# One-tile expert chunks moved to a plain fp32 up-projection, with W1 packed into the expert row and the copy and semaphore steps of the chunk pipeline adapted

A Trainium2 kernel in raw Bass, reviewed for correctness before it was run.

## The reference

~~~python
import numpy as np
import jax
import jax.numpy as jnp
def _softmax(x, axis=-1):
    return jax.nn.softmax(x, axis=axis)
def _gelu(x):
    return jax.nn.gelu(x, approximate=True)
def _silu(x):
    return jax.nn.silu(x)
def _sigmoid(x):
    return jax.nn.sigmoid(x)
def _layernorm(x, axis=-1, eps=1e-05):
    m = jnp.mean(x, axis=axis, keepdims=True)
    v = jnp.var(x, axis=axis, keepdims=True)
    return (x - m) / jnp.sqrt(v + eps)
def _scatter_add(tgt, idx, src, axis=0):
    return tgt.at[idx].add(src)
def _segment_sum(src, seg, n):
    return jax.ops.segment_sum(src, seg, n)
kernel_name = 'mk_adj_ffn_d1_adj_r2_c822c0'
def setup_inputs(seed: int=0):
    np.random.seed(seed)
    _w = jnp.asarray
    def _rec_inputs():
        import jax
        import jax.numpy as jnp
        _gk = jax.random.key(seed)
        x = 7.22e-05 + 1 * jax.random.normal(jax.random.fold_in(_gk, 1), (128, 128, 128), jnp.float32)
        _a = jax.random.bernoulli(jax.random.fold_in(_gk, 2), 0.0625, (128, 128, 128))
        _a = jnp.logical_or(_a, jnp.swapaxes(_a, -1, -2))
        _a = jnp.logical_or(_a, jnp.eye(128, dtype=bool))
        _af = _a.astype(jnp.float32)
        _af = _af * jax.random.uniform(jax.random.fold_in(_gk, 3), (128, 128, 128), jnp.float32, 0.05, 1)
        adj = _af
        return (x, adj)
    x, adj = _rec_inputs()
    def _L0_gnn_setup():
        import jax, jax.numpy as jnp
        import numpy as np
        B, K, H = (32, 512, 128)
        LN_EPS = 1e-05
        def layer_norm(x, gamma, beta):
            mu = jnp.mean(x, axis=-1, keepdims=True)
            var = jnp.mean(jnp.square(x - mu), axis=-1, keepdims=True)
            return (x - mu) * jax.lax.rsqrt(var + LN_EPS) * gamma + beta
        key = jax.random.key(seed)
        k1, k2, k3, k4 = jax.random.split(key, 4)
        x = jax.random.normal(k1, (B, K, H), dtype=jnp.float32)
        adj = jax.random.uniform(k2, (B, K, K), dtype=jnp.float32)
        s = 1.0 / np.sqrt(H)
        W_rel = jax.random.normal(k3, (H, H), dtype=jnp.float32) * s
        b_rel = jnp.zeros((H,), dtype=jnp.float32)
        W_root = jax.random.normal(k4, (H, H), dtype=jnp.float32) * s
        ln_gamma = jnp.ones((H,), dtype=jnp.float32)
        ln_beta = jnp.zeros((H,), dtype=jnp.float32)
        return {'x': x, 'adj': adj, 'W_rel': W_rel, 'b_rel': b_rel, 'W_root': W_root, 'ln_gamma': ln_gamma, 'ln_beta': ln_beta}
    _L0_gnn_all = _L0_gnn_setup()
    _L0_gnn_in = {k: v for k, v in _L0_gnn_all.items() if k in ('W_rel', 'b_rel', 'W_root', 'ln_gamma', 'ln_beta')}
    del _L0_gnn_all
    def _L0_ffn_setup():
        import jax, jax.numpy as jnp
        import numpy as np
        B, S, D, E, H, K = (4, 2048, 128, 8, 256, 2)
        key = jax.random.key(seed)
        ks = jax.random.split(key, 6)
        x = jax.random.normal(ks[0], (B, S, D), jnp.float32)
        Wg = jax.random.normal(ks[1], (D, E), jnp.float32) * 0.02
        bg = jnp.zeros((E,), jnp.float32)
        W1 = jax.random.normal(ks[2], (E, D, H), jnp.float32) * 0.02
        b1 = jnp.zeros((E, H), jnp.float32)
        W2 = jax.random.normal(ks[3], (E, H, D), jnp.float32) * 0.02
        b2 = jnp.zeros((E, D), jnp.float32)
        return {'x': x, 'Wg': Wg, 'bg': bg, 'W1': W1, 'b1': b1, 'W2': W2, 'b2': b2}
    _L0_ffn_all = _L0_ffn_setup()
    _L0_ffn_in = {k: v for k, v in _L0_ffn_all.items() if k in ('Wg', 'bg', 'W1', 'b1', 'W2', 'b2')}
    del _L0_ffn_all
    return {'x': x, 'adj': adj, 'L0_gnn_W_rel': _L0_gnn_in['W_rel'], 'L0_gnn_b_rel': _L0_gnn_in['b_rel'], 'L0_gnn_W_root': _L0_gnn_in['W_root'], 'L0_gnn_ln_gamma': _L0_gnn_in['ln_gamma'], 'L0_gnn_ln_beta': _L0_gnn_in['ln_beta'], 'L0_ffn_Wg': _L0_ffn_in['Wg'], 'L0_ffn_bg': _L0_ffn_in['bg'], 'L0_ffn_W1': _L0_ffn_in['W1'], 'L0_ffn_b1': _L0_ffn_in['b1'], 'L0_ffn_W2': _L0_ffn_in['W2'], 'L0_ffn_b2': _L0_ffn_in['b2']}
def reference(x, adj, L0_gnn_W_rel, L0_gnn_b_rel, L0_gnn_W_root, L0_gnn_ln_gamma, L0_gnn_ln_beta, L0_ffn_Wg, L0_ffn_bg, L0_ffn_W1, L0_ffn_b1, L0_ffn_W2, L0_ffn_b2):
    import jax
    import jax.numpy as jnp
    def _L0_gnn_ref(x, adj, W_rel, b_rel, W_root, ln_gamma, ln_beta):
        import jax, jax.numpy as jnp
        import numpy as np
        B, K, H = (32, 512, 128)
        LN_EPS = 1e-05
        def layer_norm(x, gamma, beta):
            mu = jnp.mean(x, axis=-1, keepdims=True)
            var = jnp.mean(jnp.square(x - mu), axis=-1, keepdims=True)
            return (x - mu) * jax.lax.rsqrt(var + LN_EPS) * gamma + beta
        h = layer_norm(x, ln_gamma, ln_beta)
        agg = jnp.einsum('bij,bjh->bih', adj, h)
        conv = jnp.einsum('bkh,ho->bko', agg, W_rel) + b_rel + jnp.einsum('bkh,ho->bko', h, W_root)
        return x + jax.nn.relu(conv)
    def _L0_ffn_ref(x, Wg, bg, W1, b1, W2, b2):
        import jax, jax.numpy as jnp
        import numpy as np
        B, S, D, E, H, K = (4, 2048, 128, 8, 256, 2)
        Bv, Sv, Dv = x.shape
        gate_scores = x @ Wg + bg
        _, idx = jax.lax.top_k(gate_scores, K)
        mask = jax.nn.one_hot(idx, E, dtype=x.dtype).sum(axis=-2)
        xf = x.reshape(-1, Dv)
        mf = mask.reshape(-1, E)
        h = jax.nn.gelu(jnp.einsum('td,edh->teh', xf, W1) + b1[None], approximate=False)
        y = jnp.einsum('teh,ehd->ted', h, W2) + b2[None]
        out = jnp.einsum('ted,te->td', y, mf)
        return out.reshape(Bv, Sv, Dv)
    x = x + _L0_gnn_ref(_layernorm(x, axis=-1), adj, L0_gnn_W_rel, L0_gnn_b_rel, L0_gnn_W_root, L0_gnn_ln_gamma, L0_gnn_ln_beta)
    x = x + _L0_ffn_ref(_layernorm(x, axis=-1), L0_ffn_Wg, L0_ffn_bg, L0_ffn_W1, L0_ffn_b1, L0_ffn_W2, L0_ffn_b2)
    return x
_drawn_inputs = setup_inputs
def setup_inputs(seed=0):
    import zlib
    import numpy as np
    out = dict(_drawn_inputs(seed))
    spreads = {'L0_gnn_b_rel': (0.0, 0.299),
     'L0_gnn_ln_gamma': (1.0, 0.2),
     'L0_gnn_ln_beta': (0.0, 0.1),
     'L0_ffn_bg': (0.0, 0.1),
     'L0_ffn_b1': (0.0, 0.8),
     'L0_ffn_b2': (0.0, 0.1)}
    factors = {'L0_ffn_W1': 2.962}
    for name, (base, spread) in spreads.items():
        noise = np.random.default_rng([zlib.crc32(name.encode()), seed]).standard_normal(out[name].shape)
        drawn = base * np.exp(spread * noise) if base else spread * noise
        out[name] = jnp.asarray(drawn.astype(out[name].dtype))
    for name, factor in factors.items():
        out[name] = (out[name] * factor).astype(out[name].dtype)
    return out
~~~

## The kernel before

This version passed the check below.

Parts that the change does not touch are left out, as marked.

~~~python
from contextlib import ExitStack
import numpy as np
import concourse.bass as bass
from concourse import mybir
F32 = mybir.dt.float32
F32R = mybir.dt.float32r
BF16 = mybir.dt.bfloat16
U32 = mybir.dt.uint32
I32 = mybir.dt.int32
ALU = mybir.AluOpType
ACT = mybir.ActivationFunctionType
AX = mybir.AxisListType
P = 128
GRAPHS = 128
TOKENS = GRAPHS * P
UB = 4
UNITS = GRAPHS // UB
A_DEEP = 8
A_LOOPS = UNITS // A_DEEP
LOADS = 4
E = 8
HID = 256
HT = HID // P
EPS = 1e-5
PAIRS = [(a, b) for a in range(E) for b in range(a + 1, E)]
NG = len(PAIRS)
CJ = 2
C = CJ * P
REGION = C + TOKENS
HALVES = (TOKENS - NG) // P + NG
NARROW = NG + 1
WIDE = (HALVES - NARROW + 1) // 2
CHUNKS = WIDE + NARROW
BUFS = 4
C_DEEP = 3 * BUFS
C_LOOPS = NARROW // BUFS
LATE = C_DEEP * (C_LOOPS + 1) - CHUNKS
ROW = 132
ID, MEAN, VAR, RSTD = P, P + 1, P + 2, P + 3
PACK = HT * P + HT
BIG = 1e38
T_IDENT = 0
T_TRI = T_IDENT + P
T_W = T_TRI + P
T_CODE = T_W + E
T_BASE = T_CODE + NG
T_VALS = T_BASE + NG
T_PAIR = T_VALS + 5 * NG
T_SINGLE = T_PAIR + 1
T_SIZE = T_SINGLE + 1
T_ROW = T_SIZE + 1
T_COLS = T_ROW + CJ + 1
def tiles(k, q):
    return 1 if q % 3 == 1 and (not isinstance(k, int) or k > 0 or q >= C_DEEP - BUFS) else CJ
NARROW_CHUNKS = slice(C_DEEP - 2 - LATE, CHUNKS, 3)
def constants():
# ... lines 57 to 65 left out
    narrow = np.zeros(P, bool)
    narrow[NARROW_CHUNKS] = True
    assert narrow.sum() == NARROW == C_DEEP // 3 * C_LOOPS + 1 and 2 * WIDE + NARROW >= HALVES
    t[:, T_PAIR] = np.where(narrow, -1, np.cumsum(~narrow) - 1)
    t[:, T_SINGLE] = np.where(narrow, np.cumsum(narrow) - 1, -1)
    t[CHUNKS:, T_PAIR] = -1
    t[:, T_SIZE] = np.where(narrow, P, C)
    t[:, T_ROW:T_ROW + CJ] = CJ * np.arange(P)[:, None] + np.arange(CJ)
    t[:, T_ROW + CJ] = np.arange(P)
    ids = (np.arange(P)[:, None] + P * np.arange(GRAPHS)[None, :]).astype(np.uint32)
    pad = np.zeros((P, CJ * ROW), np.uint32)
    pad[:, ID::ROW] = TOKENS
    return t, ids, pad
def back(k, q, d, deep):
    return (k, q - d) if q >= d else (k - 1, q - d + deep)
def exists(k, q, d, deep, n):
    return not isinstance(k, int) or 0 <= deep * k + q - d < n
def unit(k, q, d=0):
    return exists(k, q, d, A_DEEP, UNITS)
def number(k, q):
    return C_DEEP * k + q - LATE
def chunk(k, q, d=0):
    return exists(k, q, LATE + d, C_DEEP, CHUNKS)
def scattered(k, q):
    if isinstance(k, int) and k == 0:
        return 16 * sum(tiles(0, i) for i in range(LATE + q % BUFS, q, BUFS))
    first = sum(tiles(0, i) for i in range(LATE + q % BUFS, C_DEEP, BUFS))
    body = sum(tiles(1, i) for i in range(0, C_DEEP, BUFS))
    return 16 * (first + body * (k - 1) + sum(tiles(1, i) for i in range(q % BUFS, q, BUFS)))
def build(nc, x, adj, W_rel, b_rel, W_root, gamma, beta, Wg, bg, W1, b1, W2, b2, table, ids, pad, out):
    rows_dram = nc.dram_tensor("rows_by_group", [NG * REGION, ROW], F32, kind="Internal").ap()
    with ExitStack() as ctx:
        def sb(name, shape, dt=F32):
            return ctx.enter_context(nc.sbuf_tensor(name, shape, dt))
        def sem(name):
            return ctx.enter_context(nc.semaphore(name))
        def sems(name, n):
            return [sem(f"{name}{i}") for i in range(n)]
        tab = sb("tab", [P, T_COLS])
        ident = tab[:, T_IDENT:T_IDENT + P]
        tok_ids = sb("tok_ids", [P, GRAPHS], U32)
        pad_rows = sb("pad_rows", [P, CJ * ROW], U32)
        tri = sb("tri", [P, P], BF16)
        tri_rest = sb("tri_rest", [P, P], BF16)
# ... lines 110 to 112 left out
        base_row = sb("base_row", [1, 2 * UB, NG])
        w_in = sb("w_in", [P, 2, P])
        w_gam = sb("w_gam", [P, 2, P])
        center = sb("center", [P, P])
        gam = sb("gam", [P, 1])
        bet = sb("bet", [P, 1])
        bet_mat = sb("bet_mat", [P, P])
        brel_b = sb("brel_b", [P, P])
        const_b = sb("const_b", [P, 2, P])
        part = sb("part", [P, 2, P])
        const_hml = sb("const_hml", [P, 3, 2, P], BF16)
        const_k = sb("const_k", [P, 2, P], BF16)
        wg_in = sb("wg_in", [P, E])
        wg = sb("wg", [P, E])
        bgb = sb("bgb", [P, E])
        w1_in = sb("w1_in", [P, E, HID])
        w1_hl = sb("w1_hl", [P, E, 2, HID], F32R)
        experts = sb("experts", [P, E, PACK])
        b2b = sb("b2b", [P, E, P])
        b2_pair = sb("b2_pair", [P, NG, P])
        xin = sb("xin", [P, LOADS, UB, P])
        ain = sb("ain", [P, LOADS, UB, P])
        st1 = sb("st1", [P, 2, UB, 6])
        mv1 = sb("mv1", [P, 2, UB, 2])
        var1 = sb("var1", [P, 2, 2, UB])
        std1 = sb("std1", [P, 2, 2, UB])
        rstd1 = sb("rstd1", [P, 4, 2, UB])
        xr_scale = sb("xr_scale", [P, 4, UB])
        bias = sb("bias", [P, 4, 2, UB])
        st2 = sb("st2", [P, 2, UB, 6])
        var2 = sb("var2", [P, 2, UB])
# ... lines 144 to 152 left out
        PB = 2 * UB
# ... lines 154 to 187 left out
        last_at = sb("last_at", [P, NG])
        near = sb("near", [P, NG])
        picked = sb("picked", [P, 5, NG])
        chunk_cols = sb("chunk_cols", [P, 5], I32)
        repeated = sb("repeated", [P, P])
        drop = sb("drop", [P, P, CJ])
        chunk_tab = sb("chunk_tab", [1, CHUNKS * 4], I32)
        rows = sb("rows", [P, BUFS, CJ, ROW])
        rows_u = rows[:, :, :, :].bitcast(U32)
        row_ids = sb("row_ids", [P, BUFS, CJ], U32)
        out_ids = sb("out_ids", [P, BUFS, CJ], U32)
        w1buf = sb("w1buf", [P, BUFS, 2, 2, HID], F32R)
        wbuf = sb("wbuf", [P, BUFS, 2, PACK])
        xs = sb("xs", [P, 2, CJ, P])
        xsT = sb("xsT", [P, 2, 2, C], F32R)
        xb = sb("xb", [P, BUFS, CJ, P])
        gT = sb("gT", [P, 2, 2, HT, C])
        ob = sb("ob", [P, BUFS, CJ, P])
        bank = [ctx.enter_context(nc.psum_tensor(f"bank{i}", [P, 512], F32)) for i in range(8)]
        def four(b):
            return b[:, :].rearrange("p (b c) -> p b c", b=UB)
        ps_a, ps_z, ps_x1, ps_p = four(bank[0]), four(bank[1]), four(bank[3]), four(bank[4])
        ps_c = [four(bank[2]), four(bank[5])]
        ps_g = bank[6][:, 0:PB * E].rearrange("p (b e) -> p b e", b=PB)
        ps_r = bank[7][:, 0:PB * NG].rearrange("p (b g) -> p b g", b=PB)
        ps_cb = bank[5][:, 0:2 * P].rearrange("p (w c) -> p w c", w=2)
        ps_wg = bank[6][:, 0:E]
        ps_xs = [bank[0][:, 0:C], bank[7][:, 0:C]]
        ps_h = [[bank[1 + 2 * t + s][:, :].rearrange("p (k c) -> p k c", k=HT) for s in range(2)] for t in range(2)]
        ps_y = [bank[5 + t][:, 0:C].rearrange("p (j c) -> p j c", j=CJ) for t in range(2)]
        s_tab = sem("tables_in")
        s_small = sem("small_weights_in")
        s_exp = sem("experts_in")
        s_pad = sem("padding_rows_out")
        s_ready = sem("constants_built")
# ... lines 223 to 225 left out
        s_ids_in = sem("token_ids_and_padding_rows_in")
        s_b2 = sem("b2_pairs_and_w1_parts_step")
        s_x = sems("x_in", LOADS)
        s_adj = sems("adj_in", LOADS)
# ... lines 230 to 266 left out
        s_rows = sems("rows_in", BUFS)
        s_w = sem("weights_copied")
        s_xs = sem("chunk_normed")
        s_xb = sem("rows_used")
        s_ids = sem("ids_taken")
        s_w2 = sem("second_weights_copied")
        s_psxs = sem("chunk_xT_in_psum")
        s_xsT = sem("chunk_xT_high_part_ready")
        s_xsL = sem("chunk_xT_low_part_ready")
        s_h = sem("hidden_in_psum")
        s_gel = sem("gelu_ready")
        s_y = sem("y_in_psum")
# ... lines 279 to 282 left out
        SMALL = 7
        EXPERT_LOADS = 2 + 2 * HT
        block = ctx.enter_context(nc.Block())
        @block.sync
        def _(sp):
            sp.dma_start(tab[:, :], table).then_inc(s_tab, 16)
            def load(k, q):
                m, n = q % LOADS, A_DEEP * k + q
                if unit(k, q, LOADS):
                    sp.wait_ge(s_xr, n + 1 - LOADS)
                    sp.wait_ge(s_xr_last, n + 1 - LOADS)
                    sp.wait_ge(s_psa, n + 1 - LOADS)
                sp.dma_start(xin[:, m], x[bass.ds(UB * A_DEEP * k + UB * q, UB)].rearrange("b p c -> p b c"))\
                    .then_inc(s_x[m], 16)
                sp.dma_start(ain[:, m], adj[bass.ds(UB * A_DEEP * k + UB * q, UB)].rearrange("b p c -> p b c"))\
                    .then_inc(s_adj[m], 16)
            for q in range(LOADS):
                load(0, q)
            sp.dma_start(b2b[:, :, :], b2[None, :, :].to_broadcast([P, E, P])).then_inc(s_exp, 16)
            sp.dma_start(w1_in[:, :, :], W1.rearrange("e d h -> d e h")).then_inc(s_exp, 16)
            for k in range(HT):
                sp.dma_start(experts[:, :, k * P:(k + 1) * P],
                             W2[:, k * P:(k + 1) * P, :].rearrange("e h d -> h e d")).then_inc(s_exp, 16)
                sp.dma_start(experts[:, :, HT * P + k], b1[:, k * P:(k + 1) * P].rearrange("e h -> h e"),
                             allow_slow_non_contiguous=True).then_inc(s_exp, 16)
            sp.dma_start(pad_rows[:, :], pad).then_inc(s_ids_in, 16)
            sp.dma_start(tok_ids[:, :], ids).then_inc(s_ids_in, 16)
            sp.wait_ge(s_ids_in, 32)
            padding = rows_dram.bitcast(U32).rearrange("(g r) c -> g r c", g=NG)[:, 0:C, :]\
                .rearrange("g (p j) c -> p g (j c)", j=CJ)
            some = NG // (A_DEEP - LOADS)
            for q in range(LOADS, A_DEEP):
                load(0, q)
                g = some * (q - LOADS)
                sp.dma_start(padding[:, g:g + some], pad_rows[:, None, :].to_broadcast([P, some, CJ * ROW]))\
                    .then_inc(s_pad, 16)
            with sp.Fori(1, A_LOOPS) as k:
                for q in range(A_DEEP):
                    load(k, q)
            sp.wait_ge(s_tbd, 1)
            sp.dma_start(chunk_tab[0:1, :].rearrange("o (c v) -> o c v", v=4), chunk_cols[0:CHUNKS, 0:4])\
                .then_inc(s_tbm, 16)
            sp.wait_ge(s_tbm, 16)
            sp.wait_ge(s_pad, 16 * (A_DEEP - LOADS))
            for q in range(A_DEEP):
                sp.wait_ge(s_scat[q], 16 * UB * A_LOOPS)
            def load_rows(k, q):
                n, m, size = number(k, q), q % BUFS, tiles(k, q) * P
                if chunk(k, q, BUFS):
                    sp.wait_ge(s_xb, n + 1 - BUFS)
                first = sp.value_load(chunk_tab[0:1, bass.ds(4 * n, 1)], min_val=0, max_val=NG * REGION - size)
                sp.dma_start(rows[:, m, 0:tiles(k, q)],
                             rows_dram[bass.ds(first, size)].rearrange("(p j) c -> p j c", j=tiles(k, q)))\
                    .then_inc(s_rows[m], 16)
            for q in range(LATE, C_DEEP):
                load_rows(0, q)
            with sp.Fori(1, C_LOOPS + 1) as k:
                for q in range(C_DEEP):
                    load_rows(k, q)
            for m in range(BUFS):
                sp.wait_ge(s_out[m], scattered(C_LOOPS + 1, m))
        @block.gpsimd
        def _(pool):
            pool.memset(ones[:, :], 1.0).then_inc(s_ready, 1)
            pool.memset(ones_row[:, :], 1.0).then_inc(s_ready, 1)
            pool.memset(ones_f[:, :], 1.0).then_inc(s_ready, 1)
            pool.memset(zero_g[:, :], 0.0).then_inc(s_ready, 1)
            pool.wait_ge(s_exp, 16 * EXPERT_LOADS)
            g = 0
            for a in range(E - 1):
                n = E - 1 - a
                pool.tensor_tensor(b2_pair[:, g:g + n], b2b[:, a:a + 1].to_broadcast([P, n, P]), b2b[:, a + 1:E],
                                   ALU.add)
                g += n
            pool.tensor_copy(w1_hl[:, :, 0], w1_in[:, :, :]).then_inc(s_b2, 1)
            pool.wait_ge(s_b2, 1)
            pool.tensor_tensor(w1_hl[:, :, 1], w1_in[:, :, :], w1_hl[:, :, 0].bitcast(F32), ALU.subtract)\
                .then_inc(s_b2, 1)
            pool.wait_ge(s_ids_in, 32)
            def scatter(k, q):
                n, pair = A_DEEP * k + q, A_DEEP // 2 * k + q // 2
                if unit(k, q, A_DEEP):
                    pool.wait_ge(s_scat[q], 16 * UB * k)
                pool.sem_inc(s_turn_pool, 1)
                pool.tensor_copy(row_u[:, q, :, ID], tok_ids[:, bass.ds(UB * A_DEEP * k + UB * q, UB)])\
                    .then_inc(s_rid, 1)
                pool.wait_ge(s_rid, n + 1)
                pool.wait_ge(s_pos, pair + 1)
                pool.sem_inc(s_turn_pool, 1)
                for b in range(UB):
                    g = UB * (q % 2) + b
                    pool.indirect_dma_start(rows_dram,
                                            bass.IndirectOffsetOnAxis(ap=pos[:, q // 2, g:g + 1], axis=0),
                                            row[:, q, b], None).then_inc(s_scat[q], 16)
            for q in range(A_DEEP):
                scatter(0, q)
            with pool.Fori(1, A_LOOPS) as k:
                for q in range(A_DEEP):
                    scatter(k, q)
            def scatter_out(k, q):
                m = q % BUFS
                pool.wait_ge(s_ob, number(k, q) + 1)
                pool.sem_inc(s_turn_pool, 1)
                for j in range(tiles(k, q)):
                    pool.indirect_dma_start(out, bass.IndirectOffsetOnAxis(ap=out_ids[:, m, j:j + 1], axis=0),
                                            ob[:, m, j], None, bounds_check=TOKENS - 1, oob_is_err=False)\
                        .then_inc(s_out[m], 16)
            for q in range(LATE, C_DEEP):
                scatter_out(0, q)
            with pool.Fori(1, C_LOOPS + 1) as k:
                for q in range(C_DEEP):
                    scatter_out(k, q)
        @block.scalar
        def _(act):
# ... lines 397 to 403 left out
            def adj_transposed(k, q):
                n, t = A_DEEP * k + q, q % 2
                act.wait_ge(s_psa, n + 1)
                if unit(k, q, 2):
                    act.wait_ge(s_conv, n - 1)
                act.activation(aT[:, t], ps_a, ACT.Copy).then_inc(s_aT, 1)
            def products_copied(k, q):
                n, t = A_DEEP * k + q, q % 2
                act.wait_ge(s_pspr, n + 1)
                if unit(k, q, 2):
                    act.wait_ge(s_conv, n - 1)
                act.activation(pr[:, t], ps_p, ACT.Copy).then_inc(s_pr, 1)
            def normed(k, q):
                n, t = A_DEEP * k + q, q % 2
# ... lines 418 to 420 left out
                for b in range(UB):
                    last = act.activation(z[:, t, b], xin[:, q % LOADS, b], ACT.Identity,
                                          bias=bias[:, q % 4, 1, b:b + 1], scale=rstd1[:, q % 4, 1, b:b + 1])
                last.then_inc(s_z, 1)
            def z_transposed(k, q):
                n, t = A_DEEP * k + q, q % 2
                act.wait_ge(s_psz, n + 1)
                if unit(k, q, 2):
                    act.wait_ge(s_conv, n - 1)
                act.activation(zT[:, t], ps_z, ACT.Copy).then_inc(s_zT, 1)
            def x1_transposed(k, q):
                n, t = A_DEEP * k + q, q % 2
                act.wait_ge(s_psx1, n + 1)
                if unit(k, q, 2):
                    act.wait_ge(s_gate, n - 1)
                act.activation(x1T[:, t], ps_x1, ACT.Copy).then_inc(s_x1T, 1)
            def residual(k, q):
                n, t = A_DEEP * k + q, q % 2
                if unit(k, q, 2):
                    act.wait_ge(s_x1, n - 1)
                for b in range(UB - 1):
                    last = act.activation(xr[:, t, b], xin[:, q % LOADS, b], ACT.Identity,
                                          bias=bias[:, q % 4, 0, b:b + 1], scale=xr_scale[:, q % 4, b:b + 1])
                last.then_inc(s_xr, 1)
            def stds1(k, q):
# ... lines 446 to 463 left out
                    if unit(k, q, 1):
                        z_transposed(*back(k, q, 1, A_DEEP))
                    if unit(k, q):
                        stds1(k, q)
                    if unit(k, q, 2):
                        residual(*back(k, q, 2, A_DEEP))
            slots(0)
            with act.Fori(1, A_LOOPS) as k:
                slots(k)
            slots(A_LOOPS)
            def second_weights(k, q):
                n, m = number(k, q), q % BUFS
                if chunk(k, q, BUFS):
                    act.wait_ge(s_y, n + 1 - BUFS)
                e = act.value_load(chunk_tab[0:1, bass.ds(4 * n + 2, 1)], min_val=0, max_val=E - 1)
                act.activation(w1buf[:, m, 1], w1_hl[:, bass.ds(e, 1)].rearrange("p o w c -> p (o w) c"), ACT.Copy)
                act.activation(wbuf[:, m, 1], experts[:, bass.ds(e, 1)].rearrange("p o c -> p (o c)"), ACT.Copy)\
                    .then_inc(s_w2, 1)
            def chunk_xT(k, q):
                n, t, size = number(k, q), q % 2, tiles(k, q) * P
                act.wait_ge(s_psxs, n + 1)
                if chunk(k, q, 2):
                    act.wait_ge(s_h, n - 1)
                act.activation(xsT[:, t, 0, 0:size], ps_xs[t][:, 0:size], ACT.Copy).then_inc(s_xsT, 1)
            def gelus(k, q):
                n, t, m, size = number(k, q), q % 2, q % BUFS, tiles(k, q) * P
                act.wait_ge(s_w, n + 1)
                act.wait_ge(s_h, n + 1)
                if chunk(k, q, 2):
                    act.wait_ge(s_y, n - 1)
                for s in range(2):
                    for h in range(HT):
                        last = act.activation(gT[:, t, s, h, 0:size], ps_h[t][s][:, h, 0:size], ACT.Gelu,
                                              bias=wbuf[:, m, s, HT * P + h:HT * P + h + 1])
                last.then_inc(s_gel, 1)
            def chunk_slots(k):
                for q in range(C_DEEP):
                    if chunk(k, q):
                        second_weights(k, q)
                        chunk_xT(k, q)
                    if chunk(k, q, 1):
                        gelus(*back(k, q, 1, C_DEEP))
            act.activation(gelu_warm[:, :], zero_g[:, 0:1], ACT.Gelu)
            act.wait_ge(s_tbm, 16)
            act.wait_ge(s_exp, 16 * EXPERT_LOADS)
            act.wait_ge(s_b2, 2)
            chunk_slots(0)
            with act.Fori(1, C_LOOPS + 1) as k:
                chunk_slots(k)
            chunk_slots(C_LOOPS + 1)
        @block.vector
        def _(dve):
# ... lines 516 to 527 left out
            def fold_constants():
# ... lines 529 to 534 left out
                dve.wait_ge(s_const, 4)
                dve.tensor_tensor(part[:, :, :], const_b[:, :, :], const_hml[:, 0], ALU.subtract).then_inc(s_const, 1)
                dve.wait_ge(s_const, 5)
                dve.tensor_copy(const_hml[:, 1], part[:, :, :]).then_inc(s_const, 1)
                dve.wait_ge(s_const, 6)
                dve.tensor_tensor(part[:, :, :], part[:, :, :], const_hml[:, 1], ALU.subtract).then_inc(s_const, 1)
                dve.wait_ge(s_const, 7)
                dve.tensor_copy(const_hml[:, 2], part[:, :, :]).then_inc(s_const, 1)
# ... lines 543 to 587 left out
            def last_residual(k, q):
                m, b = q % 4, UB - 1
                dve.wait_ge(s_coef, A_DEEP * k + q + 1)
                dve.tensor_scalar(xr[:, q % 2, b], xin[:, q % LOADS, b], xr_scale[:, m, b:b + 1],
                                  bias[:, m, 0, b:b + 1], ALU.mult, ALU.add).then_inc(s_xr_last, 1)
            def stats2(k, q, b):
                if b == 0:
# ... lines 595 to 611 left out
            TOP_STEPS = 12
# ... lines 613 to 733 left out
            STEPS = 0
# ... lines 735 to 743 left out
            dve.wait_ge(s_cnt, UNITS // 2)
            step(dve.tensor_tensor(cnt[:, :], ps_r[:, 0], base, ALU.subtract))
            step(dve.tensor_scalar(cnt_up[:, :], cnt[:, :], float(P - 1), None, ALU.add))
            dve.tensor_scalar(halves_i[:, 0], cnt_up[:, :], C.bit_length() - 1, None, ALU.logical_shift_right)
# ... lines 748 to 752 left out
            step(last)
            dve.tensor_tensor(c_beg[:, :, :], c_end[:, :, :], halves[:, :, :], ALU.subtract)
            step(dve.tensor_scalar(over[:, :], narrow_no, c_end[:, 1, NG - 1:NG], None, ALU.subtract))
            dve.tensor_scalar(is_over[:, :], over[:, :], 0.0, None, ALU.is_ge)
            step(dve.tensor_scalar(over_i[:, :], over[:, :], 0.0, None, ALU.max))
# ... lines 758 to 765 left out
            for w, no in ((0, pair_no[:, :]), (1, narrow_no)):
                dve.tensor_scalar(in_beg[:, w], c_beg[:, w], no, None, ALU.is_le)
                dve.tensor_scalar(in_end[:, w], c_end[:, w], no, None, ALU.is_gt)
            dve.tensor_scalar(at_both[:, 0], c_beg[:, 0], pair_at[:, :], -float(C), ALU.subtract, ALU.mult)
            dve.tensor_scalar(at_both[:, 1], halves[:, 0], float(C), None, ALU.mult)
            step(dve.tensor_scalar(last_at[:, :], cnt[:, :], tab[:, T_SIZE:T_SIZE + 1], None, ALU.subtract))
            step(dve.tensor_tensor(in_both[:, :, :], in_beg[:, :, :], in_end[:, :, :], ALU.mult))
            dve.tensor_tensor(in_g[:, :], in_both[:, 0], in_both[:, 1], ALU.add)
            step(dve.tensor_tensor(at_both[:, :, :], at_both[:, :, :], in_both[:, :, :], ALU.mult))
            step(dve.tensor_tensor(at[:, :], at_both[:, 0], at_both[:, 1], ALU.add))
            step(dve.tensor_tensor(near[:, :], at[:, :], last_at[:, :], ALU.min))
            dve.tensor_tensor(vals[:, 4], at[:, :], near[:, :], ALU.subtract)
            step(dve.tensor_tensor(vals[:, 0], near[:, :], base, ALU.add))
            step(dve.tensor_tensor(picked[:, :, :], vals, in_g[:, None, :].to_broadcast([P, 5, NG]), ALU.mult))
# ... lines 780 to 783 left out
            dve.wait_ge(s_repb, 1)
            dve.tensor_tensor(drop[:, :, :], tab[:, None, T_ROW:T_ROW + CJ].to_broadcast([P, P, CJ]),
                              bank[0][:, 0:P, None].to_broadcast([P, P, CJ]), ALU.is_lt).then_inc(s_rep, 1)
            dve.wait_ge(s_rep, 2)
            dve.tensor_tensor(drop[:, NARROW_CHUNKS, 0],
                              tab[:, T_ROW + CJ:T_ROW + CJ + 1].to_broadcast([P, NARROW]),
                              bank[0][:, NARROW_CHUNKS], ALU.is_lt).then_inc(s_rep, 1)
            dve.wait_ge(s_rep, 3)
            dve.tensor_scalar(drop[:, :, :], drop[:, :, :], float(TOKENS), None, ALU.mult).then_inc(s_rep, 1)
            dve.wait_ge(s_rep, 4)
            dve.wait_ge(s_tbm, 16)
            dve.wait_ge(s_b2, 2)
            def value(n, v, top):
                return dve.value_load(chunk_tab[0:1, bass.ds(4 * n + v, 1)], min_val=0, max_val=top)
            def prepare(k, q, e, g):
                n, t, m, nt = number(k, q), q % 2, q % BUFS, tiles(k, q)
                if chunk(k, q, BUFS):
                    dve.wait_ge(s_y, n + 1 - BUFS)
                dve.tensor_copy(w1buf[:, m, 0], w1_hl[:, bass.ds(e, 1)].rearrange("p o w c -> p (o w) c"))
                dve.tensor_copy(wbuf[:, m, 0], experts[:, bass.ds(e, 1)].rearrange("p o c -> p (o c)"))\
                    .then_inc(s_w, 1)
                dve.wait_ge(s_rows[m], 16 * (C_DEEP // BUFS * k + q // BUFS + 1 - LATE // BUFS))
                if chunk(k, q, 2):
                    dve.wait_ge(s_psxs, n - 1)
                for j in range(nt):
                    last = dve.tensor_scalar(xs[:, t, j], rows[:, m, j, 0:P], rows[:, m, j, MEAN:MEAN + 1],
                                             rows[:, m, j, RSTD:RSTD + 1], ALU.subtract, ALU.mult)
                last.then_inc(s_xs, 1)
                if chunk(k, q, BUFS):
                    dve.wait_ge(s_ob, n + 1 - BUFS)
                dve.tensor_tensor(row_ids[:, m, 0:nt], rows_u[:, m, 0:nt, ID],
                                  drop[:, bass.ds(n, 1), 0:nt].rearrange("p o j -> p (o j)"), ALU.add)\
                    .then_inc(s_ids, 1)
                dve.tensor_tensor(xb[:, m, 0:nt], rows[:, m, 0:nt, 0:P],
                                  b2_pair[:, bass.ds(g, 1)].to_broadcast([P, nt, P]), ALU.add).then_inc(s_xb, 1)
            def low_part(k, q):
                n, t, size = number(k, q), q % 2, tiles(k, q) * P
                dve.wait_ge(s_xsT, n + 1)
                dve.tensor_tensor(xsT[:, t, 1, 0:size], ps_xs[t][:, 0:size], xsT[:, t, 0, 0:size].bitcast(F32),
                                  ALU.subtract).then_inc(s_xsL, 1)
            def finish(k, q):
                n, t, m, nt = number(k, q), q % 2, q % BUFS, tiles(k, q)
                dve.wait_ge(s_y, n + 1)
                if chunk(k, q, BUFS):
                    dve.wait_ge(s_out[m], scattered(k, q))
                dve.wait_ge(s_ids, n + 1)
                dve.tensor_copy(out_ids[:, m, 0:nt], row_ids[:, m, 0:nt])
                dve.wait_ge(s_xb, n + 1)
                dve.tensor_tensor(ob[:, m, 0:nt], ps_y[t][:, 0:nt], xb[:, m, 0:nt], ALU.add).then_inc(s_ob, 1)
            def chunk_slots(k):
                for q in range(C_DEEP):
                    if chunk(k, q):
                        e, g = value(number(k, q), 1, E - 1), value(number(k, q), 3, NG - 1)
                    if chunk(k, q, 4):
                        finish(*back(k, q, 4, C_DEEP))
                    if chunk(k, q):
                        prepare(k, q, e, g)
                    if chunk(k, q, 1):
                        low_part(*back(k, q, 1, C_DEEP))
            chunk_slots(0)
# ... lines 844 to 847 left out
        def _(pe):
# ... lines 849 to 864 left out
            def products(k, q):
# ... lines 866 to 869 left out
                else:
                    pe.wait_ge(s_const, 11)
                pe.matmul(ps_p, ones[:, :], const_k[:, 0, None, :].to_broadcast([P, UB, P]), start=True, stop=False,
                          skip_group_check=True)
                for b in range(UB):
                    last = pe.matmul(ps_p[:, b], zT[:, t, b], w_gam[:, 0], start=False, stop=b == UB - 1,
                                     skip_group_check=True)
                last.then_inc(s_pspr, 1)
            def conv(k, q):
                n, t = A_DEEP * k + q, q % 2
                if unit(k, q, 2):
                    pe.wait_ge(s_x1, n - 1)
                pe.matmul(ps_c[t], ones[:, :], const_k[:, 1, None, :].to_broadcast([P, UB, P]), start=True, stop=False,
                          skip_group_check=True)
                pe.wait_ge(s_zT, n + 1)
                for b in range(UB):
                    pe.matmul(ps_c[t][:, b], zT[:, t, b], w_gam[:, 1], start=False, stop=False,
                              skip_group_check=True)
                pe.wait_ge(s_aT, n + 1)
                pe.wait_ge(s_pr, n + 1)
                for b in range(UB):
                    last = pe.matmul(ps_c[t][:, b], aT[:, t, b], pr[:, t, b], start=False, stop=b == UB - 1,
                                     skip_group_check=True)
                last.then_inc(s_conv, 1)
            def x1_transposes(k, q):
# ... lines 895 to 901 left out
            def gates(k, q):
# ... lines 903 to 906 left out
                for b in range(UB):
                    last = pe.matmul(ps_g[:, UB * t + b], x1T[:, t, b], wg[:, :], start=True, stop=True)
                last.then_inc(s_gate, 1)
            def ranks(pair):
                pe.wait_ge(s_hot, pair + 1)
                last = pe.matmul(ps_r, tri[:, :], onehot[:, :, :], start=False, stop=False, skip_group_check=True)
                for b in range(PB - 1):
                    m = PB - 1 - b
                    last = pe.matmul(ps_r[:, b + 1:PB], ones[:, :], onehot[:, b:b + 1].to_broadcast([P, m, NG]),
                                     start=False, stop=False, skip_group_check=True)
                last.then_inc(s_rank, 1)
            def counts(pair):
                pe.wait_ge(s_rread, pair + 1)
                pe.matmul(ps_r, tri_rest[:, :], onehot[:, :, :], start=False, stop=False, skip_group_check=True)
                for b in range(1, PB):
                    last = pe.matmul(ps_r[:, 0:b], ones[:, :], onehot[:, b:b + 1].to_broadcast([P, b, NG]),
                                     start=False, stop=False, skip_group_check=True)
                last.then_inc(s_cnt, 1)
            def slots(k):
# ... lines 926 to 945 left out
            pe.wait_ge(s_setup, 6)
            pe.matmul(ps_r, ones_row[:, :], base_row[:, :, :], start=True, stop=False, skip_group_check=True)
            pe.matmul(ps_cb, bet_mat[:, :], w_in[:, :, :], start=True, stop=True)
            pe.matmul(ps_wg, center[:, :], wg_in[:, :], start=True, stop=True).then_inc(s_fold, 1)
            slots(0)
            with pe.Fori(1, A_LOOPS) as k:
                slots(k)
            slots(A_LOOPS)
            pe.wait_ge(s_rep, 1)
            pe.matmul(bank[0][:, 0:P], ones_f[:, :], repeated[:, :], start=True, stop=True).then_inc(s_repb, 1)
            def chunk_transpose(k, q):
                n, t, nt = number(k, q), q % 2, tiles(k, q)
                pe.wait_ge(s_xs, n + 1)
                if chunk(k, q, 2):
                    pe.wait_ge(s_xsL, n - 1)
                for j in range(nt):
                    last = pe.transpose(ps_xs[t][:, j * P:(j + 1) * P], xs[:, t, j], ident)
                last.then_inc(s_psxs, 1)
            def up(k, q):
                n, t, m, size = number(k, q), q % 2, q % BUFS, tiles(k, q) * P
                pe.wait_ge(s_w, n + 1)
                pe.wait_ge(s_w2, n + 1)
                pe.wait_ge(s_xsL, n + 1)
                if chunk(k, q, 2):
                    pe.wait_ge(s_gel, n - 1)
                for s in range(2):
                    for h in range(HT):
                        for w, v in ((0, 0), (0, 1), (1, 0)):
                            last = pe.matmul(ps_h[t][s][:, h, 0:size], w1buf[:, m, s, w, h * P:(h + 1) * P],
                                             xsT[:, t, v, 0:size], start=w + v == 0, stop=w == 1)
                last.then_inc(s_h, 1)
            def down(k, q):
                n, t, m, nt = number(k, q), q % 2, q % BUFS, tiles(k, q)
                pe.wait_ge(s_gel, n + 1)
                if chunk(k, q, 2):
                    pe.wait_ge(s_ob, n - 1)
                for j in range(nt):
                    for s in range(2):
                        for h in range(HT):
                            last = pe.matmul(ps_y[t][:, j], gT[:, t, s, h, j * P:(j + 1) * P],
                                             wbuf[:, m, s, h * P:(h + 1) * P],
                                             start=s + h == 0, stop=s + h == HT)
                last.then_inc(s_y, 1)
            def chunk_slots(k):
                for q in range(C_DEEP):
                    if chunk(k, q):
                        chunk_transpose(k, q)
                    if chunk(k, q, 1):
                        up(*back(k, q, 1, C_DEEP))
                    if chunk(k, q, 2):
                        down(*back(k, q, 2, C_DEEP))
            chunk_slots(0)
            with pe.Fori(1, C_LOOPS + 1) as k:
                chunk_slots(k)
            chunk_slots(C_LOOPS + 1)
INPUTS = ["x", "adj", "L0_gnn_W_rel", "L0_gnn_b_rel", "L0_gnn_W_root", "L0_gnn_ln_gamma", "L0_gnn_ln_beta",
          "L0_ffn_Wg", "L0_ffn_bg", "L0_ffn_W1", "L0_ffn_b1", "L0_ffn_W2", "L0_ffn_b2"]
def kernel(**inputs):
# ... lines 1004 to 1011 left out
    for name, a in named:
        arrays[f"in_{name}"] = a
        args.append(nc.dram_tensor(f"in_{name}", a.shape, _mybir.dt.from_np(a.dtype), kind="ExternalInput").ap())
    out = nc.dram_tensor("out_rows", (TOKENS, P), _mybir.dt.float32, kind="ExternalOutput").ap()
    build(nc, *args, out)
    r = _run(nc, [arrays], core_ids=[0])
    return r.results[0]["out_rows"].reshape(GRAPHS, P, P)
~~~

## The change

One-tile chunks stop using the three-term F32R split for the first expert matmul. They use a single fp32 matmul per expert and hidden half instead. W1 joins W2 and b1 in `experts`, so a narrow chunk copies one full packed row and a wide chunk copies `w1buf` plus the row without W1. The vector engine copies a narrow chunk's transposed rows from PSUM into `xsT_narrow`. ScalarE only advances the count of `s_xsT` for that chunk, so every later wait keeps its chunk number.

~~~diff
--- before.py
+++ after.py
@@ -32,13 +32,14 @@
 WIDE = (HALVES - NARROW + 1) // 2
 CHUNKS = WIDE + NARROW
 BUFS = 4
 C_DEEP = 3 * BUFS
+LEFT_OUT = {CJ: HID, 1: 0}
 C_LOOPS = NARROW // BUFS
 LATE = C_DEEP * (C_LOOPS + 1) - CHUNKS
 ROW = 132
 ID, MEAN, VAR, RSTD = P, P + 1, P + 2, P + 3
-PACK = HT * P + HT
+PACK = HID + HT * P + HT
 BIG = 1e38
 T_IDENT = 0
 T_TRI = T_IDENT + P
 T_W = T_TRI + P
@@ -124,9 +125,8 @@
         const_k = sb("const_k", [P, 2, P], BF16)
         wg_in = sb("wg_in", [P, E])
         wg = sb("wg", [P, E])
         bgb = sb("bgb", [P, E])
-        w1_in = sb("w1_in", [P, E, HID])
         w1_hl = sb("w1_hl", [P, E, 2, HID], F32R)
         experts = sb("experts", [P, E, PACK])
         b2b = sb("b2b", [P, E, P])
         b2_pair = sb("b2_pair", [P, NG, P])
@@ -199,8 +199,9 @@
         w1buf = sb("w1buf", [P, BUFS, 2, 2, HID], F32R)
         wbuf = sb("wbuf", [P, BUFS, 2, PACK])
         xs = sb("xs", [P, 2, CJ, P])
         xsT = sb("xsT", [P, 2, 2, C], F32R)
+        xsT_narrow = sb("xsT_narrow", [P, P])
         xb = sb("xb", [P, BUFS, CJ, P])
         gT = sb("gT", [P, 2, 2, HT, C])
         ob = sb("ob", [P, BUFS, CJ, P])
         bank = [ctx.enter_context(nc.psum_tensor(f"bank{i}", [P, 512], F32)) for i in range(8)]
@@ -298,13 +299,13 @@
                     .then_inc(s_adj[m], 16)
             for q in range(LOADS):
                 load(0, q)
             sp.dma_start(b2b[:, :, :], b2[None, :, :].to_broadcast([P, E, P])).then_inc(s_exp, 16)
-            sp.dma_start(w1_in[:, :, :], W1.rearrange("e d h -> d e h")).then_inc(s_exp, 16)
+            sp.dma_start(experts[:, :, 0:HID], W1.rearrange("e d h -> d e h")).then_inc(s_exp, 16)
             for k in range(HT):
-                sp.dma_start(experts[:, :, k * P:(k + 1) * P],
+                sp.dma_start(experts[:, :, HID + k * P:HID + (k + 1) * P],
                              W2[:, k * P:(k + 1) * P, :].rearrange("e h d -> h e d")).then_inc(s_exp, 16)
-                sp.dma_start(experts[:, :, HT * P + k], b1[:, k * P:(k + 1) * P].rearrange("e h -> h e"),
+                sp.dma_start(experts[:, :, HID + HT * P + k], b1[:, k * P:(k + 1) * P].rearrange("e h -> h e"),
                              allow_slow_non_contiguous=True).then_inc(s_exp, 16)
             sp.dma_start(pad_rows[:, :], pad).then_inc(s_ids_in, 16)
             sp.dma_start(tok_ids[:, :], ids).then_inc(s_ids_in, 16)
             sp.wait_ge(s_ids_in, 32)
@@ -353,11 +354,11 @@
                 n = E - 1 - a
                 pool.tensor_tensor(b2_pair[:, g:g + n], b2b[:, a:a + 1].to_broadcast([P, n, P]), b2b[:, a + 1:E],
                                    ALU.add)
                 g += n
-            pool.tensor_copy(w1_hl[:, :, 0], w1_in[:, :, :]).then_inc(s_b2, 1)
+            pool.tensor_copy(w1_hl[:, :, 0], experts[:, :, 0:HID]).then_inc(s_b2, 1)
             pool.wait_ge(s_b2, 1)
-            pool.tensor_tensor(w1_hl[:, :, 1], w1_in[:, :, :], w1_hl[:, :, 0].bitcast(F32), ALU.subtract)\
+            pool.tensor_tensor(w1_hl[:, :, 1], experts[:, :, 0:HID], w1_hl[:, :, 0].bitcast(F32), ALU.subtract)\
                 .then_inc(s_b2, 1)
             pool.wait_ge(s_ids_in, 32)
             def scatter(k, q):
                 n, pair = A_DEEP * k + q, A_DEEP // 2 * k + q // 2
@@ -475,17 +476,23 @@
                 n, m = number(k, q), q % BUFS
                 if chunk(k, q, BUFS):
                     act.wait_ge(s_y, n + 1 - BUFS)
                 e = act.value_load(chunk_tab[0:1, bass.ds(4 * n + 2, 1)], min_val=0, max_val=E - 1)
-                act.activation(w1buf[:, m, 1], w1_hl[:, bass.ds(e, 1)].rearrange("p o w c -> p (o w) c"), ACT.Copy)
-                act.activation(wbuf[:, m, 1], experts[:, bass.ds(e, 1)].rearrange("p o c -> p (o c)"), ACT.Copy)\
+                skip = LEFT_OUT[tiles(k, q)]
+                if skip:
+                    act.activation(w1buf[:, m, 1], w1_hl[:, bass.ds(e, 1)].rearrange("p o w c -> p (o w) c"), ACT.Copy)
+                act.activation(wbuf[:, m, 1, skip:PACK],
+                               experts[:, bass.ds(e, 1), skip:PACK].rearrange("p o c -> p (o c)"), ACT.Copy)\
                     .then_inc(s_w2, 1)
             def chunk_xT(k, q):
-                n, t, size = number(k, q), q % 2, tiles(k, q) * P
+                n, t = number(k, q), q % 2
+                if tiles(k, q) < CJ:
+                    act.sem_inc(s_xsT, 1)
+                    return
                 act.wait_ge(s_psxs, n + 1)
                 if chunk(k, q, 2):
                     act.wait_ge(s_h, n - 1)
-                act.activation(xsT[:, t, 0, 0:size], ps_xs[t][:, 0:size], ACT.Copy).then_inc(s_xsT, 1)
+                act.activation(xsT[:, t, 0], ps_xs[t], ACT.Copy).then_inc(s_xsT, 1)
             def gelus(k, q):
                 n, t, m, size = number(k, q), q % 2, q % BUFS, tiles(k, q) * P
                 act.wait_ge(s_w, n + 1)
                 act.wait_ge(s_h, n + 1)
@@ -493,9 +500,9 @@
                     act.wait_ge(s_y, n - 1)
                 for s in range(2):
                     for h in range(HT):
                         last = act.activation(gT[:, t, s, h, 0:size], ps_h[t][s][:, h, 0:size], ACT.Gelu,
-                                              bias=wbuf[:, m, s, HT * P + h:HT * P + h + 1])
+                                              bias=wbuf[:, m, s, PACK - HT + h:PACK - HT + h + 1])
                 last.then_inc(s_gel, 1)
             def chunk_slots(k):
                 for q in range(C_DEEP):
                     if chunk(k, q):
@@ -798,11 +805,13 @@
             def prepare(k, q, e, g):
                 n, t, m, nt = number(k, q), q % 2, q % BUFS, tiles(k, q)
                 if chunk(k, q, BUFS):
                     dve.wait_ge(s_y, n + 1 - BUFS)
-                dve.tensor_copy(w1buf[:, m, 0], w1_hl[:, bass.ds(e, 1)].rearrange("p o w c -> p (o w) c"))
-                dve.tensor_copy(wbuf[:, m, 0], experts[:, bass.ds(e, 1)].rearrange("p o c -> p (o c)"))\
-                    .then_inc(s_w, 1)
+                skip = LEFT_OUT[nt]
+                if skip:
+                    dve.tensor_copy(w1buf[:, m, 0], w1_hl[:, bass.ds(e, 1)].rearrange("p o w c -> p (o w) c"))
+                dve.tensor_copy(wbuf[:, m, 0, skip:PACK],
+                                experts[:, bass.ds(e, 1), skip:PACK].rearrange("p o c -> p (o c)")).then_inc(s_w, 1)
                 dve.wait_ge(s_rows[m], 16 * (C_DEEP // BUFS * k + q // BUFS + 1 - LATE // BUFS))
                 if chunk(k, q, 2):
                     dve.wait_ge(s_psxs, n - 1)
                 for j in range(nt):
@@ -816,12 +825,18 @@
                     .then_inc(s_ids, 1)
                 dve.tensor_tensor(xb[:, m, 0:nt], rows[:, m, 0:nt, 0:P],
                                   b2_pair[:, bass.ds(g, 1)].to_broadcast([P, nt, P]), ALU.add).then_inc(s_xb, 1)
             def low_part(k, q):
-                n, t, size = number(k, q), q % 2, tiles(k, q) * P
+                n, t = number(k, q), q % 2
+                if tiles(k, q) < CJ:
+                    dve.wait_ge(s_psxs, n + 1)
+                    if chunk(k, q, 3):
+                        dve.wait_ge(s_h, n - 2)
+                    dve.tensor_copy(xsT_narrow[:, :], ps_xs[t][:, 0:P]).then_inc(s_xsL, 1)
+                    return
                 dve.wait_ge(s_xsT, n + 1)
-                dve.tensor_tensor(xsT[:, t, 1, 0:size], ps_xs[t][:, 0:size], xsT[:, t, 0, 0:size].bitcast(F32),
-                                  ALU.subtract).then_inc(s_xsL, 1)
+                dve.tensor_tensor(xsT[:, t, 1], ps_xs[t], xsT[:, t, 0].bitcast(F32), ALU.subtract)\
+                    .then_inc(s_xsL, 1)
             def finish(k, q):
                 n, t, m, nt = number(k, q), q % 2, q % BUFS, tiles(k, q)
                 dve.wait_ge(s_y, n + 1)
                 if chunk(k, q, BUFS):
@@ -961,19 +976,23 @@
                 for j in range(nt):
                     last = pe.transpose(ps_xs[t][:, j * P:(j + 1) * P], xs[:, t, j], ident)
                 last.then_inc(s_psxs, 1)
             def up(k, q):
-                n, t, m, size = number(k, q), q % 2, q % BUFS, tiles(k, q) * P
+                n, t, m = number(k, q), q % 2, q % BUFS
                 pe.wait_ge(s_w, n + 1)
                 pe.wait_ge(s_w2, n + 1)
                 pe.wait_ge(s_xsL, n + 1)
                 if chunk(k, q, 2):
                     pe.wait_ge(s_gel, n - 1)
                 for s in range(2):
                     for h in range(HT):
+                        if tiles(k, q) < CJ:
+                            last = pe.matmul(ps_h[t][s][:, h, 0:P], wbuf[:, m, s, h * P:(h + 1) * P],
+                                             xsT_narrow[:, :], start=True, stop=True)
+                            continue
                         for w, v in ((0, 0), (0, 1), (1, 0)):
-                            last = pe.matmul(ps_h[t][s][:, h, 0:size], w1buf[:, m, s, w, h * P:(h + 1) * P],
-                                             xsT[:, t, v, 0:size], start=w + v == 0, stop=w == 1)
+                            last = pe.matmul(ps_h[t][s][:, h], w1buf[:, m, s, w, h * P:(h + 1) * P],
+                                             xsT[:, t, v], start=w + v == 0, stop=w == 1)
                 last.then_inc(s_h, 1)
             def down(k, q):
                 n, t, m, nt = number(k, q), q % 2, q % BUFS, tiles(k, q)
                 pe.wait_ge(s_gel, n + 1)
@@ -982,9 +1001,9 @@
                 for j in range(nt):
                     for s in range(2):
                         for h in range(HT):
                             last = pe.matmul(ps_y[t][:, j], gT[:, t, s, h, j * P:(j + 1) * P],
-                                             wbuf[:, m, s, h * P:(h + 1) * P],
+                                             wbuf[:, m, s, HID + h * P:HID + (h + 1) * P],
                                              start=s + h == 0, stop=s + h == HT)
                 last.then_inc(s_y, 1)
             def chunk_slots(k):
                 for q in range(C_DEEP):
~~~

## The check

The check is the build for the chip, then a run in the instruction-level simulator with its race detector on. The run must end, and the outputs must be finite and agree with the reference within bounds. The ways it can end:

A. it passes
B. a data race: two accesses to the same memory (SBUF, PSUM or DRAM) that nothing orders, a PSUM bank conflict among them
C. a semaphore race: a wait that different increments can meet, or an increment or clear that is not ordered with a wait and can change what the wait sees
D. deadlock or hang: instructions wait on each other for ever, whether the build finds the cycle, the simulator stops, or the run times out
E. NaN or inf turns up in an output or on the way
F. wrong values: finite, but they differ from the reference by more than the check allows
G. a read of memory that was never written or still holds another tile's data, or an access out of bounds
H. the build refuses the kernel: no space, an operand or instruction that the hardware rules do not allow, or a check of the builder such as low-precision accumulation
I. the chip stops the program with an error

## The review, before the run

**Chunk numbers.** NARROW = 29, WIDE = 63, CHUNKS = 92 and LATE = 4. Narrow chunks are 6, 9, 12, …, 90. The first is (k=0, q=10). `back` from a symbolic `k` yields `(k-1, 10)`, which `tiles` also calls narrow, so all engines agree on the kind of each chunk.

**`s_xsT`, the place of least trust.** Its count now comes from two kinds of increment. A wide chunk increments on completion of `act.activation(xsT[:, t, 0], ps_xs[t], ACT.Copy).then_inc(s_xsT, 1)`. A narrow chunk runs `act.sem_inc(s_xsT, 1)` and returns, with no wait before it. The Trainium skill's VectorE page counts a semaphore op among the instructions the sequencer handles alone. Its PSUM page says a sequencer increment waits only for earlier instructions to be dispatched, not completed.

Take wide chunk 5 and narrow chunk 6. ScalarE's order is:
- the copy for chunk 5;
- `gelus(4)`;
- `second_weights(6)`;
- `sem_inc` for chunk 6.

`low_part(5)` on the vector engine waits for `s_xsT >= 6`. Chunks 0 to 4 give 5. The sixth increment may be chunk 5's copy or chunk 6's `sem_inc`.

The waits in between do not order the two. `gelus(4)` waits for `s_w >= 5`, `s_h >= 5` and `s_y >= 3`. `second_weights(6)` waits for `s_y >= 3`. `up(4)` needs `low_part(4)`, not chunk 5's copy. No semaphore proves that copy complete before the `sem_inc`.

If the wait is met early, `low_part(5)` reads `xsT[:, t, 0]` while it is being written. `s_xsL` then also releases `up(5)` and the overwrite of `ps_xs[t]`. The pair recurs at every narrow chunk: (8, 9), (11, 12) and so on.

In practice the wait on `s_h` makes the copy likely to finish first, so values would probably come out right. A race detector judges ordering, though. The wide chunk two places before a narrow one is safe: `gelus(n-2)` waits for `up(n-2)`, which needs its `low_part`.

**`xsT_narrow`.** It is a single buffer, rewritten every third chunk. `dve.wait_ge(s_h, n - 2)` means `up(n-3)`, the previous reader, is done. The read is ordered by `s_xsL >= n+1`. Safe.

**`ps_xs[t]` for narrow chunks.** The copy waits for `s_psxs >= n+1`, and the transpose of n+2 waits for `s_xsL >= n+1`. ScalarE no longer reads it. Safe.

**`wbuf` and `w1buf`.** Writers wait for `s_y >= n+1-BUFS`, so the `up`, `gelus` and `down` of n-4 are finished. A narrow chunk writes all 514 columns. A wide chunk writes 256:514 and reads only W2 and the bias there. A narrow chunk never reads `w1buf`. No unwritten read.

**Layout.** W1 is at 0:256, W2 at 256:512 and b1 at 512:514. `PACK - HT + h` and `HID + h * P` match the DMA offsets. The six loads still match EXPERT_LOADS.

**Shapes.** Merging a dimension of size one after slicing already occurs in `drop[:, bass.ds(n, 1), 0:nt]`. The new `skip:PACK` slice should pass likewise.

**PSUM groups.** Each narrow matmul starts and stops its own group in disjoint columns. A later start clears bits, not the finished data. Numerics can only improve.

**Deadlock.** Before `low_part(n)` the vector engine already waited in `finish(n-3)` for `down(n-3)`, so the new `s_h` wait adds no cycle. All 92 increments of each pipeline semaphore remain.

**Space.** Removing `w1_in` frees 8192 bytes per partition, and `experts` and `wbuf` grow by 8192 each. With `xsT_narrow` the net rise is 8704 bytes. The visible tensors come to about 145 KB. With a guess for the hidden ones the total is near 200 KB, against about 213 KB usable. Probably fits, but unproven.

Chances: A 31%, B 7%, C 47%, D 2%, E 1%, F 2%, G 1%, H 8%, I 1%.

Forecast: C.

## The result

The version failed with a semaphore race.

~~~text
SemaphoreRace: Activation (I-1861) increments semaphore 172:chunk_xT_high_part_ready from 6 to 7 and is not ordered after DVE (I-4053)'s wait for it >= 6, which can be met by Activation (I-1836) (incremented it to 6) and also by this update: on hardware the wait may pass after either.
~~~

## The repair

A later version passed the same check. Against the failing version:

~~~diff
--- before.py
+++ after.py
@@ -81,18 +81,23 @@
     return (k, q - d) if q >= d else (k - 1, q - d + deep)
 def exists(k, q, d, deep, n):
     return not isinstance(k, int) or 0 <= deep * k + q - d < n
 def unit(k, q, d=0):
     return exists(k, q, d, A_DEEP, UNITS)
 def number(k, q):
     return C_DEEP * k + q - LATE
 def chunk(k, q, d=0):
     return exists(k, q, LATE + d, C_DEEP, CHUNKS)
+def wide_chunks(k, q):
+    if isinstance(k, int) and k == 0:
+        return sum(tiles(0, i) == CJ for i in range(LATE, q + 1))
+    body = sum(tiles(1, i) == CJ for i in range(C_DEEP))
+    return wide_chunks(0, C_DEEP - 1) + body * (k - 1) + sum(tiles(1, i) == CJ for i in range(q + 1))
 def scattered(k, q):
     if isinstance(k, int) and k == 0:
         return 16 * sum(tiles(0, i) for i in range(LATE + q % BUFS, q, BUFS))
     first = sum(tiles(0, i) for i in range(LATE + q % BUFS, C_DEEP, BUFS))
     body = sum(tiles(1, i) for i in range(0, C_DEEP, BUFS))
     return 16 * (first + body * (k - 1) + sum(tiles(1, i) for i in range(q % BUFS, q, BUFS)))
 def build(nc, x, adj, W_rel, b_rel, W_root, gamma, beta, Wg, bg, W1, b1, W2, b2, table, ids, pad, out):
     rows_dram = nc.dram_tensor("rows_by_group", [NG * REGION, ROW], F32, kind="Internal").ap()
     with ExitStack() as ctx:
@@ -479,21 +484,18 @@
                 e = act.value_load(chunk_tab[0:1, bass.ds(4 * n + 2, 1)], min_val=0, max_val=E - 1)
                 skip = LEFT_OUT[tiles(k, q)]
                 if skip:
                     act.activation(w1buf[:, m, 1], w1_hl[:, bass.ds(e, 1)].rearrange("p o w c -> p (o w) c"), ACT.Copy)
                 act.activation(wbuf[:, m, 1, skip:PACK],
                                experts[:, bass.ds(e, 1), skip:PACK].rearrange("p o c -> p (o c)"), ACT.Copy)\
                     .then_inc(s_w2, 1)
             def chunk_xT(k, q):
                 n, t = number(k, q), q % 2
-                if tiles(k, q) < CJ:
-                    act.sem_inc(s_xsT, 1)
-                    return
                 act.wait_ge(s_psxs, n + 1)
                 if chunk(k, q, 2):
                     act.wait_ge(s_h, n - 1)
                 act.activation(xsT[:, t, 0], ps_xs[t], ACT.Copy).then_inc(s_xsT, 1)
             def gelus(k, q):
                 n, t, m, size = number(k, q), q % 2, q % BUFS, tiles(k, q) * P
                 act.wait_ge(s_w, n + 1)
                 act.wait_ge(s_h, n + 1)
                 if chunk(k, q, 2):
@@ -501,18 +503,19 @@
                 for s in range(2):
                     for h in range(HT):
                         last = act.activation(gT[:, t, s, h, 0:size], ps_h[t][s][:, h, 0:size], ACT.Gelu,
                                               bias=wbuf[:, m, s, PACK - HT + h:PACK - HT + h + 1])
                 last.then_inc(s_gel, 1)
             def chunk_slots(k):
                 for q in range(C_DEEP):
                     if chunk(k, q):
                         second_weights(k, q)
+                    if chunk(k, q) and tiles(k, q) == CJ:
                         chunk_xT(k, q)
                     if chunk(k, q, 1):
                         gelus(*back(k, q, 1, C_DEEP))
             act.activation(gelu_warm[:, :], zero_g[:, 0:1], ACT.Gelu)
             act.wait_ge(s_tbm, 16)
             act.wait_ge(s_exp, 16 * EXPERT_LOADS)
             act.wait_ge(s_b2, 2)
             chunk_slots(0)
             with act.Fori(1, C_LOOPS + 1) as k:
@@ -827,19 +830,19 @@
                                   b2_pair[:, bass.ds(g, 1)].to_broadcast([P, nt, P]), ALU.add).then_inc(s_xb, 1)
             def low_part(k, q):
                 n, t = number(k, q), q % 2
                 if tiles(k, q) < CJ:
                     dve.wait_ge(s_psxs, n + 1)
                     if chunk(k, q, 3):
                         dve.wait_ge(s_h, n - 2)
                     dve.tensor_copy(xsT_narrow[:, :], ps_xs[t][:, 0:P]).then_inc(s_xsL, 1)
                     return
-                dve.wait_ge(s_xsT, n + 1)
+                dve.wait_ge(s_xsT, wide_chunks(k, q))
                 dve.tensor_tensor(xsT[:, t, 1], ps_xs[t], xsT[:, t, 0].bitcast(F32), ALU.subtract)\
                     .then_inc(s_xsL, 1)
             def finish(k, q):
                 n, t, m, nt = number(k, q), q % 2, q % BUFS, tiles(k, q)
                 dve.wait_ge(s_y, n + 1)
                 if chunk(k, q, BUFS):
                     dve.wait_ge(s_out[m], scattered(k, q))
                 dve.wait_ge(s_ids, n + 1)
                 dve.tensor_copy(out_ids[:, m, 0:nt], row_ids[:, m, 0:nt])
~~~

## Which parts matter

Each of these was run through the same check:

- only the part of the repair at lines 90 to 90 (from `def scattered(k, q):`) of the failing version: failed with a semaphore race, as before
- only the part of the repair at lines 488 to 490 (from `if tiles(k, q) < CJ:`) of the failing version: failed with a data race ("PsumBankConflict: PSUM bank conflict (core 0): DVE READ(bank0) and the earlier Activation READ(bank0) both use PSUM bank 0, partitions 0-31, and nothing orders them: the earlier instruction is Activation instruction #464 and engine DVE is only synchronized with Activation instructions through #458. Two engines may not access one 2048-byte PSUM bank within the same 32-partition quadrant at the same time, reads included and whether or not their bytes overlap (here partitions 0-127 on Activation and 0-127 on DVE): the bank is one single-ported RAM per parti")
- only the part of the repair at lines 510 to 510 (from `chunk_xT(k, q)`) of the failing version: deadlocked ("DeadlockException: Deadlock detected! / simulate(): machine quiescent with 6 timeline(s) still parked — deadlock: /   core 0 I-1058: parked on SemWait { wait: SyncWait { sync_type: semaphore, id: 177, ant_name: Some("out_rows_ready"), wait_mode: sem_ge_imm, wait_value: Some(7), wait_reg: None }, receive_overhead_ns: 8 }")
- the repair without its part at lines 488 to 490 (from `if tiles(k, q) < CJ:`) of the failing version: passed the check
- the repair without its part at lines 510 to 510 (from `chunk_xT(k, q)`) of the failing version: failed with a data race ("PsumBankConflict: PSUM bank conflict (core 0): DVE READ(bank0) and the earlier Activation READ(bank0) both use PSUM bank 0, partitions 0-31, and nothing orders them: the earlier instruction is Activation instruction #464 and engine DVE is only synchronized with Activation instructions through #458. Two engines may not access one 2048-byte PSUM bank within the same 32-partition quadrant at the same time, reads included and whether or not their bytes overlap (here partitions 0-127 on Activation and 0-127 on DVE): the bank is one single-ported RAM per parti")
- the repair without its part at lines 836 to 836 (from `dve.wait_ge(s_xsT, n + 1)`) of the failing version: deadlocked ("DeadlockException: Deadlock detected! / simulate(): machine quiescent with 6 timeline(s) still parked — deadlock: /   core 0 I-1058: parked on SemWait { wait: SyncWait { sync_type: semaphore, id: 177, ant_name: Some("out_rows_ready"), wait_mode: sem_ge_imm, wait_value: Some(7), wait_reg: None }, receive_overhead_ns: 8 }")

## Why

**The lines.** `s_xsT` ("chunk_xT_high_part_ready") is raised in two ways in the failing version. A wide chunk raises it when its copy completes: `act.activation(xsT[:, t, 0], ps_xs[t], ACT.Copy).then_inc(s_xsT, 1)`. A narrow chunk raises it by `act.sem_inc(s_xsT, 1)` and returns, having waited for nothing. A bare increment belongs to the sequencer. It is not held until earlier ScalarE work has completed.

**The count.** LATE is 4, so chunk n of the first pass stands at q = n + 4. There `tiles(0, q)` is 1 only at q = 10, so chunks 0 to 5 are wide and chunk 6 is narrow. Chunk 5's copy is the sixth increment and chunk 6's `sem_inc` the seventh. The vector engine's `low_part(5)` waits with `dve.wait_ge(s_xsT, n + 1)`, that is for 6.

This fits the message: one Activation instruction takes the count to 6, another takes it "from 6 to 7", and the wait for `>= 6` can be met by either.

Between the two, ScalarE runs `gelus(4)` and `second_weights(6)`. Their waits are `s_w >= 5`, `s_h >= 5` and `s_y >= 3`, and none depends on chunk 5's copy.

The earlier version had a copy for every chunk. Completions on strict-FIFO ScalarE arrive in order, so the sixth increment was always chunk 5's. That version passed. By the code, the fault returns wherever a wide chunk directly precedes a narrow one, such as 8 and 9. The report shows only one place.

**The repair.** Three pieces act together:
- `if chunk(k, q) and tiles(k, q) == CJ:` keeps narrow chunks away from `chunk_xT`, so only completed copies raise `s_xsT`.
- `dve.wait_ge(s_xsT, wide_chunks(k, q))` waits for the number of wide chunks so far: 6 at chunk 5, 7 at chunk 7, 63 at chunk 91.
- `def wide_chunks(k, q):` supplies that number; alone it failed as before.

This is a cure. The second source of increments is gone, and each wait names one copy.

Deleting the branch with `sem_inc` is only tidying. The repair without that deletion passed, because the guard leaves the branch unreachable.

**The partial runs.** With the branch deleted but no guard, narrow chunks copy again on ScalarE. That copy and `dve.tensor_copy(xsT_narrow[:, :], ps_xs[t][:, 0:P])` both wait for the transpose and for earlier up-projections, not for each other. Chunk 6 has t = 0, which is bank 0, and this fits the reported conflict of two reads.

With the guard but the old wait, the count falls behind:
- Chunks 0 to 5, 7 and 8 give 8 increments, and the ninth is chunk 10's copy.
- `low_part(7)` asks for 8 and is released by chunk 8's copy.
- On the vector engine, `low_part(8)` stands in chunk 9's slot, ahead of `finish(6)` and `prepare(10)` in chunk 10's slot.
- `low_part(8)` asks for 9. Chunk 10's copy needs chunk 10's transpose, which needs `prepare(10)`.

So `low_part(8)` waits on work behind itself. `finish(6)` never makes `s_ob` 7, which fits the parked wait for 7 on "out_rows_ready". That `s_ob` bears this name is inferred, since its declaration is left out.

**Not settled.** No run shows whether the early wake-up would have changed an output.

## On a chip

It could do harm. The Trainium skill's PSUM page says a sequencer instruction's increment waits only for earlier work to be dispatched, so `low_part(5)` could read `xsT[:, t, 0]` before the copy completes, and could also read the bank behind `ps_xs[t]` while ScalarE reads it, which that page says raises a collision error and returns wrong data. How often the timing would allow this is not shown.

## The review in hindsight

The review was right, and named the very pair in the report: chunk 5's copy, chunk 6's `sem_inc`, and the wait for 6. The deciding step was "The sixth increment may be chunk 5's copy or chunk 6's `sem_inc`", followed by a check of every ScalarE wait between the two for a dependence on that copy.

One remark is not established: "In practice the wait on `s_h` makes the copy likely to finish first". That wait is for `up(4)`, which on TensorE follows the transpose that chunk 5's copy waits for, so it can give the copy time. But `up(4)` does not need that copy, and the wait may already be met when ScalarE reaches it. Between the copy and the `sem_inc` stand only four Gelu activations and one `wbuf` copy, fewer than the queue of 8 the skill gives for ScalarE. Nothing shown settles how likely that is.

The review also named the premature read of `xsT` but not the two engines reading one PSUM bank at the same time. Chunk 5 has t = 1, so that would be bank 7.

## What to carry to other kernels

When a change makes some trips skip the work behind a semaphore, do not keep the count level with a bare `sem_inc`: it can overtake the completion of the engine instruction before it, and a wait for the earlier number may then pass on it. Drop the increment and make each wait count only the trips that do the work, changing both sides together; the runs that dropped the increment but kept the old wait deadlocked, and those that deleted the branch without skipping the copy hit a PSUM bank conflict. For each wait, ask whether the next increment in program order could arrive in place of the intended one.
